# A change to a kernel

A Trainium2 kernel in Tile. Each change is traced through the code before it is run; then its result is given, and at the end why.

## The reference

~~~python
import numpy as np
import jax
import jax.numpy as jnp
def _softmax(x, axis=-1):
    return jax.nn.softmax(x, axis=axis)
def _gelu(x):
    return jax.nn.gelu(x, approximate=True)
def _silu(x):
    return jax.nn.silu(x)
def _sigmoid(x):
    return jax.nn.sigmoid(x)
def _layernorm(x, axis=-1, eps=1e-05):
    m = jnp.mean(x, axis=axis, keepdims=True)
    v = jnp.var(x, axis=axis, keepdims=True)
    return (x - m) / jnp.sqrt(v + eps)
def _scatter_add(tgt, idx, src, axis=0):
    return tgt.at[idx].add(src)
def _segment_sum(src, seg, n):
    return jax.ops.segment_sum(src, seg, n)
kernel_name = 'mk_prb_d1_jaxref_r4_628b53'
def setup_inputs(seed: int=0):
    np.random.seed(seed)
    _w = jnp.asarray
    def _L0_attn_setup():
        import jax, jax.numpy as jnp
        import numpy as np
        import math
        E = 512
        H = 16
        D = E // H
        def _alibi_slopes(n):
            def pow2_slopes(n):
                start = 2 ** (-2 ** (-(math.log2(n) - 3)))
                return [start * start ** i for i in range(n)]
            if math.log2(n).is_integer():
                return pow2_slopes(n)
            c = 2 ** math.floor(math.log2(n))
            return pow2_slopes(c) + _alibi_slopes(2 * c)[::2][:n - c]
        def _alibi_bias(seq_len):
            slopes = jnp.asarray(_alibi_slopes(H), dtype=jnp.float32)
            pos = jnp.arange(seq_len)
            rel = jnp.abs(pos[None, :] - pos[:, None]).astype(jnp.float32)
            return -slopes[:, None, None] * rel[None, :, :]
        key = jax.random.key(seed)
        ks = jax.random.split(key, 5)
        B, S = (2, 512)
        scale = 1.0 / math.sqrt(E)
        x = jax.random.normal(ks[0], (B, S, E), dtype=jnp.float32)
        Wq = jax.random.normal(ks[1], (E, E), dtype=jnp.float32) * scale
        Wk = jax.random.normal(ks[2], (E, E), dtype=jnp.float32) * scale
        Wv = jax.random.normal(ks[3], (E, E), dtype=jnp.float32) * scale
        Wo = jax.random.normal(ks[4], (E, E), dtype=jnp.float32) * scale
        z = jnp.zeros((E,), dtype=jnp.float32)
        return {'x': x, 'Wq': Wq, 'bq': z, 'Wk': Wk, 'bk': z, 'Wv': Wv, 'bv': z, 'Wo': Wo, 'bo': z}
    _L0_attn_in = _L0_attn_setup()
    def _L0_ffn_setup():
        import jax, jax.numpy as jnp
        import numpy as np
        TOP_K = 2
        key = jax.random.key(seed)
        k1, k2, k3, k4 = jax.random.split(key, 4)
        B, S, H, I, E = (2, 256, 512, 352, 8)
        hidden_states = jax.random.normal(k1, (B, S, H), dtype=jnp.float32)
        gate_w = jax.random.normal(k2, (E, H), dtype=jnp.float32) * (1.0 / np.sqrt(H))
        w1 = jax.random.normal(k3, (E, 2 * I, H), dtype=jnp.float32) * (1.0 / np.sqrt(H))
        w2 = jax.random.normal(k4, (E, H, I), dtype=jnp.float32) * (1.0 / np.sqrt(I))
        return {'hidden_states': hidden_states, 'gate_w': gate_w, 'w1': w1, 'w2': w2}
    _L0_ffn_in = _L0_ffn_setup()
    _d = {'L0_attn_x': _L0_attn_in['x'], 'L0_attn_Wq': _L0_attn_in['Wq'], 'L0_attn_bq': _L0_attn_in['bq'], 'L0_attn_Wk': _L0_attn_in['Wk'], 'L0_attn_bk': _L0_attn_in['bk'], 'L0_attn_Wv': _L0_attn_in['Wv'], 'L0_attn_bv': _L0_attn_in['bv'], 'L0_attn_Wo': _L0_attn_in['Wo'], 'L0_attn_bo': _L0_attn_in['bo'], 'L0_ffn_gate_w': _L0_ffn_in['gate_w'], 'L0_ffn_w1': _L0_ffn_in['w1'], 'L0_ffn_w2': _L0_ffn_in['w2']}
    _x0 = _d['L0_attn_x']
    _d['L0_attn_x'] = jax.random.normal(jax.random.fold_in(jax.random.key(seed), 1), (4, 1024, 512), dtype=_x0.dtype)
    del _x0
    return _d
def reference(L0_attn_x, L0_attn_Wq, L0_attn_bq, L0_attn_Wk, L0_attn_bk, L0_attn_Wv, L0_attn_bv, L0_attn_Wo, L0_attn_bo, L0_ffn_gate_w, L0_ffn_w1, L0_ffn_w2):
    def _L0_attn_ref(x, Wq, bq, Wk, bk, Wv, bv, Wo, bo):
        import jax, jax.numpy as jnp
        import numpy as np
        import math
        E = 512
        H = 16
        D = E // H
        def _alibi_slopes(n):
            def pow2_slopes(n):
                start = 2 ** (-2 ** (-(math.log2(n) - 3)))
                return [start * start ** i for i in range(n)]
            if math.log2(n).is_integer():
                return pow2_slopes(n)
            c = 2 ** math.floor(math.log2(n))
            return pow2_slopes(c) + _alibi_slopes(2 * c)[::2][:n - c]
        def _alibi_bias(seq_len):
            slopes = jnp.asarray(_alibi_slopes(H), dtype=jnp.float32)
            pos = jnp.arange(seq_len)
            rel = jnp.abs(pos[None, :] - pos[:, None]).astype(jnp.float32)
            return -slopes[:, None, None] * rel[None, :, :]
        B, S, _ = x.shape
        def proj(W, b):
            return (x @ W.T + b).reshape(B, S, H, D).transpose(0, 2, 1, 3)
        q = proj(Wq, bq)
        k = proj(Wk, bk)
        v = proj(Wv, bv)
        scores = jnp.einsum('bhqd,bhkd->bhqk', q, k) / math.sqrt(D)
        causal = jnp.triu(jnp.ones((S, S), dtype=bool), k=1)
        scores = jnp.where(causal[None, None], -jnp.inf, scores)
        scores = scores + _alibi_bias(S)[None]
        probs = jax.nn.softmax(scores, axis=-1)
        out = jnp.einsum('bhqk,bhkd->bhqd', probs, v)
        out = out.transpose(0, 2, 1, 3).reshape(B, S, E)
        return out @ Wo.T + bo
    def _L0_ffn_ref(hidden_states, gate_w, w1, w2):
        import jax, jax.numpy as jnp
        import numpy as np
        TOP_K = 2
        B, S, H = hidden_states.shape
        E = gate_w.shape[0]
        T = B * S
        x = hidden_states.reshape(T, H)
        logits = jnp.einsum('th,eh->te', x, gate_w)
        probs = jax.nn.softmax(logits, axis=-1)
        topw, sel = jax.lax.top_k(probs, TOP_K)
        topw = topw / jnp.sum(topw, axis=-1, keepdims=True)
        combine = jnp.zeros((T, E), dtype=x.dtype).at[jnp.arange(T)[:, None], sel].add(topw)
        gate_up = jnp.einsum('th,eoh->eto', x, w1)
        g, u = jnp.split(gate_up, 2, axis=-1)
        act = jax.nn.silu(g) * u
        expert_out = jnp.einsum('eti,ehi->eth', act, w2)
        out = jnp.einsum('eth,te->th', expert_out, combine)
        return out.reshape(B, S, H)
    x = L0_attn_x
    xn = _layernorm(x, axis=-1)
    x = x + _L0_attn_ref(xn, L0_attn_Wq, L0_attn_bq, L0_attn_Wk, L0_attn_bk, L0_attn_Wv, L0_attn_bv, L0_attn_Wo, L0_attn_bo) + _L0_ffn_ref(xn, L0_ffn_gate_w, L0_ffn_w1, L0_ffn_w2)
    return x
_drawn_inputs = setup_inputs
def setup_inputs(seed=0):
    import zlib
    import numpy as np
    out = dict(_drawn_inputs(seed))
    spreads = {'L0_attn_bq': (0.0, 0.389),
     'L0_attn_bk': (0.0, 0.8),
     'L0_attn_bv': (0.0, 0.1),
     'L0_attn_bo': (0.0, 0.1)}
    factors = {}
    for name, (base, spread) in spreads.items():
        noise = np.random.default_rng([zlib.crc32(name.encode()), seed]).standard_normal(out[name].shape)
        drawn = base * np.exp(spread * noise) if base else spread * noise
        out[name] = jnp.asarray(drawn.astype(out[name].dtype))
    for name, factor in factors.items():
        out[name] = (out[name] * factor).astype(out[name].dtype)
    return out
~~~

## The kernel

This version passes the check below. Parts that the changes do not touch are left out, as marked.

~~~python
import math
from contextlib import ExitStack
import concourse.bass as bass
import concourse.tile as tile
from concourse import mybir
from concourse.masks import make_identity
from concourse._compat import with_exitstack
F32 = mybir.dt.float32
BF16 = mybir.dt.bfloat16
U32 = mybir.dt.uint32
AF = mybir.ActivationFunctionType
ALU = mybir.AluOpType
PSUM = bass.MemoryType.PSUM
P = 128
EPS = 1e-5
MASKED = 1e30
HUGE = 3e38
def alibi_slopes(n):
    start = 2 ** (-(2 ** (-(math.log2(n) - 3))))
    return [start * start**i for i in range(n)]
@with_exitstack
def kernel_body(
# ... lines 23 to 38 left out
):
    nc = tc.nc
    T, E = x.shape
    S = T // B
    H = 16
    D = E // H
    HC = P // D
    NC = E // P
    NT = T // P
    ST = S // P
    QB = 512
    NQ = S // QB
    QT = QB // P
    NE = gateT.shape[1]
    FI = w2T.shape[1]
    slopes = alibi_slopes(H)
    const = ctx.enter_context(tc.tile_pool(name="const", bufs=1))
    dram = ctx.enter_context(tc.tile_pool(name="dram", bufs=1, space=bass.MemoryType.DRAM))
    LG = 4
    xn_d = [dram.tile([P, NC, LG * P], F32, name=f"xn_d{g}") for g in range(NT // LG)]
    xr_d = dram.tile([T, E], F32, name="xr_d")
    o_d = [dram.tile([P, NC, QB], F32, name=f"o_d{g}") for g in range(NT // QT)]
    ident = const.tile([P, P], F32, tag="ident", name="ident")
    identb = const.tile([P, P], BF16, tag="identb", name="identb")
    TOP = 2
    BLK = P
    NBLK = (T * TOP - NE) // BLK + NE
    ys_d = dram.tile([NBLK * BLK, E], F32, name="ys_d")
    slot = const.tile([P, TOP, NT], U32, tag="slot", name="slot")
    share = const.tile([P, NT, TOP], F32, tag="share", name="share")
    token = const.tile([P, NBLK], U32, tag="token", name="token")
    eid = const.tile([P, NBLK], U32, tag="eid", name="eid")
    ident = const.tile([P, P], F32, tag="ident", name="ident")
    identb = const.tile([P, P], BF16, tag="identb", name="identb")
    eps = const.tile([P, 1], F32, tag="eps", name="eps")
# ... lines 74 to 76 left out
    bq_sb = const.tile([P, NC], F32, tag="bq", name="bq_sb")
    bk_sb = const.tile([P, NC], F32, tag="bk", name="bk_sb")
    bv_sb = const.tile([P, NC], F32, tag="bv", name="bv_sb")
    bo_sb = const.tile([P, E], F32, tag="bo", name="bo_sb")
    def load_consts():
        nc.sync.dma_start(bq_sb, bq.rearrange("(c p) -> p c", p=P))
        nc.sync.dma_start(bk_sb, bk.rearrange("(c p) -> p c", p=P))
        nc.sync.dma_start(bv_sb, bv.rearrange("(c p) -> p c", p=P))
        nc.sync.dma_start(bo_sb, bo.partition_broadcast(P))
    qscale = const.tile([P, NC], F32, tag="qscale", name="qscale")
    def set_qscale():
        for h in range(H):
            p0 = (h % HC) * D
            nc.gpsimd.memset(
                qscale[p0 : p0 + D, h // HC : h // HC + 1], -1.0 / (math.sqrt(D) * slopes[h])
            )
    with ExitStack() as actx:
        wp = actx.enter_context(tc.tile_pool(name="wp", bufs=1))
        qkv = actx.enter_context(tc.tile_pool(name="qkv", bufs=1))
        sp = actx.enter_context(tc.tile_pool(name="sp", bufs=2))
        hctx = ExitStack()
        banks = {
            "ring": hctx.enter_context(tc.tile_pool(name="ps_h", bufs=7, space=PSUM)),
            "routing": hctx.enter_context(tc.tile_pool(name="ps_r", bufs=1, space=PSUM)),
        }
        def bank(shape, dtype, name):
            return banks["ring"].tile(shape, dtype, tag="s", name=name)
        INV = 3 + P // D
        NK = ST
        def set_attention():
            rel = wp.tile([P, S], F32, tag="rel", name="rel")
# ... lines 108 to 123 left out
            place = wp.tile([P, NK], F32, tag="place", name="place")
# ... lines 125 to 131 left out
            slope_sb = wp.tile([P, H], F32, tag="slope", name="slope_sb")
            kbias = wp.tile([P, H, NK], F32, tag="kbias", name="kbias")
# ... lines 134 to 136 left out
            qplace = wp.tile([P, QT, HC], F32, tag="qplace", name="qplace")
# ... lines 138 to 144 left out
            quarter = wp.tile([P, P], BF16, tag="quarter", name="quarter")
            nc.gpsimd.memset(quarter, 1.0)
            ones_b = wp.tile([P, P], BF16, tag="ones_b", name="ones_b")
# ... lines 148 to 161 left out
            pick_inv = wp.tile([P, P], BF16, tag="pick_inv", name="pick_inv")
# ... lines 163 to 167 left out
            for k in range(2):
                t3 = wp.tile([P, QT, HC, D], BF16, tag=f"terms{k}", name=f"terms{k}")
# ... lines 170 to 174 left out
        wv_sb = wp.tile([P, NC, E], F32, tag="wv", name="wv_sb")
        wo_sb = wp.tile([P, NC, E], F32, tag="wo", name="wo_sb")
        def load_wv():
            nc.sync.dma_start(wv_sb, wvT.rearrange("(i p) o -> p i o", p=P))
        def load_wo():
            nc.sync.dma_start(wo_sb, woT.rearrange("(i p) o -> p i o", p=P))
        every_row = wp.tile([P, NC, P], F32, tag="bv_rows", name="bv_rows")
        def project_bias():
            ps = bank([P, E], F32, name="pbv")
            for c in range(NC):
                nc.tensor.matmul(
                    ps,
                    lhsT=every_row[:, c, :],
                    rhs=wo_sb[:, c, :],
                    start=(c == 0),
                    stop=(c == NC - 1),
                )
            return ps
# ... lines 193 to 195 left out
        ln = lctx.enter_context(tc.tile_pool(name="ln", bufs=2))
        def once(name, shape, dtype=F32):
            return ln.tile(shape, dtype, tag=name, name=name, bufs=1)
        def after_norm(name, shape, dtype=F32):
            return ln.tile(shape, dtype, tag="xg", name=name, bufs=XG)
        gate_sb = once("gate", [P, NC, D])
        nc.gpsimd.memset(gate_sb, 0.0)
        def load_gate():
            nc.sync.dma_start(gate_sb[:, :, :NE], gateT.rearrange("(c p) n -> p c n", p=P))
        top = once("top", [P, NT, 8])
        idx = once("idx", [P, NT, 8], U32)
        chunk_sum = once("chunk_sum", [P, NE])
        nc.gpsimd.tensor_tensor(chunk_sum, ident[:, 0:NE], ident[:, D : D + NE], ALU.add)
        for c in range(2, NC):
            nc.gpsimd.tensor_tensor(chunk_sum, chunk_sum, ident[:, c * D : c * D + NE], ALU.add)
        pairs, rows, xTs, lgTs, mvs, rstds = {}, {}, {}, {}, {}, {}
        NP = NT // 2
        XG, XZ = 5, 6
        def pair_rows(d, p):
            return d[2 * p * P : 2 * (p + 1) * P, :].rearrange("(n p) e -> p n e", p=P)
        def load_pair(p, split=()):
            if XG <= p < XG + XZ:
                t = sp.tile([P, S], F32, tag="z", name=f"xz{p}", bufs=XZ)
                t = t.rearrange("p (n e) -> p n e", n=2)
            else:
                t = ln.tile([P, 2, E], F32, tag="xg", name=f"xg{p}", bufs=XG)
            pairs[p] = t
            if split:
                for n, eng in enumerate(split):
                    r0 = (2 * p + n) * P
                    eng.dma_start(t[:, n, :], x[r0 : r0 + P, :])
            else:
                nc.sync.dma_start(t, pair_rows(x, p))
        def xt(t):
            return pairs[t // 2][:, t % 2, :]
        def norm_stats(g):
            mv = ln.tile([P, LG, 2], F32, tag="mv", name=f"mv{g}")
            for n in range(LG):
                stats = ln.tile([P, 6], F32, tag="stats", name=f"stats{g}_{n}")
                nc.vector.bn_stats(stats, xt(g * LG + n))
                nc.vector.bn_aggr(mv[:, n, :], stats)
            rstd = ln.tile([P, LG, 1], F32, tag="rstd", name=f"rstd{g}")
            mvs[g], rstds[g] = mv, rstd
        def norm_root(g):
            nc.scalar.activation(rstds[g], mvs[g][:, :, 1:2], AF.Sqrt, bias=eps)
        def norm_rows(g):
            mv, rstd = mvs.pop(g), rstds.pop(g)
            nc.vector.reciprocal(rstd, rstd)
            shift = ln.tile([P, 1], F32, tag="shift", name=f"shift{g}")
            nc.vector.scalar_tensor_tensor(
                shift, mv[:, 1, 0:1], -1.0, rstd[:, 1, :], ALU.mult, ALU.mult
            )
            for n in range(LG):
                t = xt(g * LG + n)
                if n == 1:
                    nc.scalar.activation(t, t, AF.Identity, bias=shift, scale=rstd[:, n, :])
                    continue
                eng = nc.vector if n == 0 else nc.gpsimd
                eng.tensor_scalar(
                    t, t, mv[:, n, 0:1], rstd[:, n, :], ALU.subtract, ALU.mult
                )
        def norm_first():
            mv = ln.tile([P, LG, 2], F32, tag="mv", name="mv0")
            rstd = ln.tile([P, LG, 1], F32, tag="rstd", name="rstd0")
            def stats_(n):
                stats = ln.tile([P, 6], F32, tag="stats", name=f"stats0_{n}")
                nc.vector.bn_stats(stats, xt(n))
                nc.vector.bn_aggr(mv[:, n, :], stats)
                nc.scalar.activation(rstd[:, n, :], mv[:, n, 1:2], AF.Sqrt, bias=eps)
            def rows(n):
                r, m = rstd[:, n, :], mv[:, n, 0:1]
                nc.vector.reciprocal(r, r)
                if n % 2 == 0:
                    nc.vector.tensor_scalar(xt(n), xt(n), m, r, ALU.subtract, ALU.mult)
                    return
                shift = ln.tile([P, 1], F32, tag="shift", name=f"shift0_{n}")
                nc.vector.scalar_tensor_tensor(shift, m, -1.0, r, ALU.mult, ALU.mult)
                nc.scalar.activation(xt(n), xt(n), AF.Identity, bias=shift, scale=r)
# ... lines 274 to 278 left out
        def norm_turn(g):
            b, s = g // NQ, g % NQ
            if b == 0:
                xT = qkv.tile([P, NC, QB], F32, tag="xnT", name=f"xnT_{b}_{s}", bufs=2)
                xnT[b, s] = xT
            else:
                xT = ln.tile([P, NC, QB], F32, tag="xT", name=f"xT{g}", bufs=2)
            xTs[g] = xT
            for n in range(LG):
                t = g * LG + n
                ptr = bank([P, NC, P], F32, name=f"ptr{t}")
                for c in range(NC):
                    nc.tensor.transpose(ptr[:, c, :], xt(t)[:, c * P : (c + 1) * P], ident)
                nc.scalar.copy(xT[:, :, n * P : (n + 1) * P], ptr)
            for p in range(g * LG // 2, (g + 1) * LG // 2):
                nc.sync.dma_start(pair_rows(xr_d, p), pairs.pop(p))
            for p in range(g * LG // 2, (g + 1) * LG // 2):
                if XG + XZ + p < NP and p < XG:
                    load_pair(XG + XZ + p)
        def norm_gate(g):
            xT = xTs.pop(g)
            plg = bank([P, LG * P], F32, name=f"plg{g}")
            for c in range(NC):
                nc.tensor.matmul(
                    plg[c * D : (c + 1) * D, :],
                    lhsT=gate_sb[:, c, :],
                    rhs=xT[:, c, :],
                    start=True,
                    stop=True,
                    skip_group_check=True,
                )
            if g >= NQ:
                nc.scalar.dma_start(xn_d[g], xT)
            lgT = ln.tile([P, LG * P], F32, tag="lgT", name=f"lgT{g}", bufs=1)
            nc.scalar.copy(lgT, plg)
            lgTs[g] = lgT
        def norm_top(g):
# ... lines 316 to 325 left out
            logits = ln.tile([P, LG, NE], F32, tag="logits", name=f"logits{g}")
# ... lines 327 to 331 left out
        NB = T // BLK
        def set_route():
            def ramp(name, n, step=1, channel=0):
                t = once(name, [P, n])
                nc.gpsimd.iota(
                    t,
                    pattern=[[step, n]],
                    base=0,
                    channel_multiplier=channel,
                    allow_small_or_imprecise_dtypes=True,
                )
                return t
# ... lines 344 to 360 left out
        psum = banks["routing"].tile([P, QB], F32, tag="o", name="routing")
        COLS = NBLK
# ... lines 363 to 368 left out
        def norm_pick(g):
            ts = slice(g * LG, (g + 1) * LG)
            idf = ln.tile([P, LG, TOP], F32, tag="idf", name=f"idf{g}")
# ... lines 372 to 384 left out
        def norm_rank(g):
            ts = slice(g * LG, (g + 1) * LG)
            for w, of in ((before, picked), (every, ahead_)):
                nc.tensor.matmul(
                    p_rank[:, ts, :].rearrange("p t e -> p (t e)"),
                    lhsT=w,
                    rhs=of[:, ts, :].rearrange("p t e -> p (t e)"),
                    start=(w is before),
                    stop=(w is every),
                    skip_group_check=True,
                )
        def count_pairs():
            nc.tensor.matmul(
                p_count, lhsT=every, rhs=ahead_[:, NT, :], start=True, stop=True, skip_group_check=True
            )
        def route():
            def prefix(src, n, name):
                d, k = 1, 0
                while d < n:
                    dst = once(f"{name}{k % 2}", list(src.shape))
                    nc.vector.tensor_copy(dst[..., :d], src[..., :d])
                    nc.vector.tensor_tensor(dst[..., d:], src[..., d:], src[..., : n - d], ALU.add)
                    src, d, k = dst, 2 * d, k + 1
                return src
# ... lines 409 to 414 left out
            )
            blocks = once("blocks", [P, NE])
            nc.vector.tensor_reduce(blocks, more, mybir.AxisListType.X, ALU.add)
            ends = prefix(blocks, NE, "ends")
            first = once("first", [P, NE])
            nc.vector.tensor_tensor(first, ends, blocks, ALU.subtract)
            nc.vector.tensor_scalar(first, first, float(BLK), None, ALU.mult)
            rank = once("rank", [P, NT, NE])
            nc.vector.tensor_tensor(
                rank, p_rank, first.unsqueeze(1).to_broadcast([P, NT, NE]), ALU.add
            )
            slotf = once("slotf", [P, TOP, NT])
            for j in range(TOP):
                nc.vector.tensor_tensor(picks[j], picks[j], rank, ALU.mult)
                nc.vector.tensor_reduce(slotf[:, j, :], picks[j], mybir.AxisListType.X, ALU.add)
            nc.vector.tensor_copy(slot, slotf)
            bnum = once("bnum", [P, NBLK])
            over = after_norm("over", [P, NBLK, NE])
            nc.vector.tensor_tensor(
# ... lines 434 to 438 left out
            nc.vector.tensor_reduce(bnum, over, mybir.AxisListType.X, ALU.add)
            nc.vector.tensor_scalar(eid, bnum, float(NE - 1), None, ALU.min)
            part = once("part", [P, 2, TOP, NT], U32)
            nc.vector.tensor_scalar(part[:, 0], slot, 7, None, ALU.logical_shift_right)
            nc.vector.tensor_scalar(part[:, 1], slot, P - 1, None, ALU.bitwise_and)
            partf = once("partf", [P, 2, TOP, NT])
            nc.vector.tensor_copy(partf, part)
            yield
            CH = 8
            made = []
            def fill_table():
                t0, place_, both = made.pop(0)
                for k in range(TOP * CH):
                    nc.tensor.matmul(
                        ptab,
                        lhsT=place_[:, k // CH, k % CH, :],
                        rhs=both[:, k // CH, k % CH].rearrange("p v c -> p (v c)"),
                        start=(t0 == 0 and k == 0),
                        stop=(t0 + CH == NT and k == TOP * CH - 1),
                        skip_group_check=True,
                    )
            for t0 in range(0, NT, CH):
# ... lines 461 to 468 left out
                both = ln.tile([P, TOP, CH, 2, COLS], BF16, tag="xT", name=f"both{t0}", bufs=2)
                nc.scalar.activation(both[:, :, :, 0, :], col, AF.Identity, scale=iota_col)
                if t0 < NT // 2:
                    for t in range(CH):
                        nc.scalar.activation(
# ... lines 474 to 481 left out
                )
                if t0 >= NT // 2:
                    nc.vector.tensor_tensor(
                        both[:, :, :, 1, :],
# ... lines 486 to 493 left out
            fill_table()
            table = once("table", [P, 2, COLS])
            nc.vector.tensor_copy(table.rearrange("p v c -> p (v c)"), ptab)
            nc.vector.scalar_tensor_tensor(
                token, table[:, 1, :], float(P), table[:, 0, :], ALU.mult, ALU.add
            )
            ex = once("ex", [P, NT, 1])
            nc.vector.tensor_tensor(ex, top[:, :, 1:2], top[:, :, 0:1], ALU.subtract)
            nc.scalar.activation(ex, ex, AF.Exp)
            nc.vector.tensor_scalar(share[:, :, 0:1], ex, 1.0, None, ALU.add)
            nc.vector.reciprocal(share[:, :, 0:1], share[:, :, 0:1])
            nc.vector.tensor_tensor(share[:, :, 1:2], share[:, :, 0:1], ex, ALU.mult)
        def load_x(b):
            for s in range(NQ):
                t = qkv.tile([P, NC, QB], F32, tag="xnT", name=f"xnT_{b}_{s}", bufs=2)
                nc.sync.dma_start(t, xn_d[b * NQ + s])
                xnT[b, s] = t
        wqks = {}
        def load_wqk(name, b, c):
            if (name, b, c) in wqks:
                return
            t = wp.tile([P, NC, P], F32, tag="wqk", name=f"w{name}_{b}_{c}", bufs=3)
            w = (wqT if name == "q" else wkT)[:, c * P : (c + 1) * P]
            nc.sync.dma_start(t, w.rearrange("(i p) o -> p i o", p=P))
            wqks[name, b, c] = t
        def qk_pieces(b, c):
            if c == 0 and b > 0:
                load_x(b)
            for name in "qk":
                load_wqk(name, b, c)
            ws = {name: wqks.pop((name, b, c)) for name in "qk"}
            def piece(which, s):
                ps = bank([P, QB], F32, name=f"p{which}_{b}_{c}_{s}")
# ... lines 527 to 534 left out
                dst = qkv.tile([P, QB], F32, tag=which, name=f"{which}_{b}_{c}_{s}", bufs=5)
                if which == "q" and c < 2 and b == 0:
                    nc.scalar.activation(
                        dst,
# ... lines 539 to 544 left out
                elif which == "q":
# ... lines 546 to 548 left out
                    qs[b, c, s] = dst
                else:
                    nc.scalar.activation(dst, ps, AF.Identity, bias=bk_sb[:, c : c + 1])
                    ks[b, c, s] = dst
            return [lambda w=w, s=s: piece(w, s) for s in range(NQ) for w in "qk"]
        def v_pieces(b):
            def piece(t):
# ... lines 556 to 564 left out
                v = qkv.tile([P, E], F32, tag="v", name=f"v_{b}_{t}", bufs=12)
                if b == 0:
                    nc.scalar.copy(v, ps)
                else:
                    nc.vector.tensor_copy(v, ps)
                vs[b, t] = v
            return [lambda t=t: piece(t) for t in range(ST)]
        FCH = [(f, min(P, FI - f)) for f in range(0, FI, P)]
        NF = len(FCH)
        w1r = w1T.rearrange("n (c p) f -> n p c f", p=P)
        def expert_pieces():
            es, w1s, w2s, rows, xsT, acts, actT = {}, {}, {}, {}, {}, {}, {}
            def load_w1(k):
                if k == NBLK:
                    return
                es[k] = nc.sync.value_load(eid[0:1, k : k + 1], min_val=0, max_val=NE - 1)
                for c in range(NC):
                    w = phase["ex"].tile([P, 2, FI], F32, tag="w1", name=f"w1_{k}_{c}", bufs=6)
                    nc.sync.dma_start(
                        w.rearrange("p g f -> p (g f)"),
                        w1r[bass.ds(es[k], 1), :, c, :].rearrange("o p f -> p (o f)"),
                    )
                    w1s[k, c] = w
            def load_w2(k):
                if k == NBLK:
                    return
                for f, (f0, m) in enumerate(FCH):
                    w = phase["ex"].tile([P, E], F32, tag="w2", name=f"w2_{k}_{f}", bufs=4)
                    nc.sync.dma_start(
                        w[:m, :],
                        w2T[bass.ds(es[k], 1), f0 : f0 + m, :].rearrange("o p e -> p (o e)"),
                    )
                    w2s[k, f] = w
            def load_rows(k):
                if k >= NBLK:
                    return
                r = phase["ex"].tile([P, E], F32, tag="xs", name=f"xs_{k}", bufs=3)
                nc.gpsimd.indirect_dma_start(
                    out=r[:, :],
                    out_offset=None,
                    in_=xr_d[:, :],
                    in_offset=bass.IndirectOffsetOnAxis(ap=token[:, k : k + 1], axis=0),
                )
                rows[k] = r
            def turn(k):
                if k == NBLK:
                    return
                xsT[k] = phase["ex"].tile([P, NC, P], F32, tag="xsT", name=f"xsT_{k}", bufs=2)
                ps = bank([P, NC, P], F32, name=f"pxs_{k}")
                r = rows.pop(k)
                for c in range(NC):
                    nc.tensor.transpose(ps[:, c, :], r[:, c * P : (c + 1) * P], ident)
                nc.vector.tensor_copy(xsT[k], ps)
            def half_up(k, gu):
                ps = bank([P, FI], F32, name=f"p{('gate', 'up')[gu]}_{k}")
                for c in range(NC):
                    nc.tensor.matmul(
                        ps,
                        lhsT=xsT[k][:, c, :],
                        rhs=w1s[k, c][:, gu, :],
                        start=(c == 0),
                        stop=(c == NC - 1),
                    )
                return ps
            def gate(k):
                turn_act(k - 1)
                if k == NBLK:
                    return
                ps = half_up(k, 0)
                th = phase["ex"].tile([P, FI], F32, tag="th", name=f"th_{k}", bufs=2)
                nc.scalar.activation(th, ps, AF.Tanh, scale=0.5)
                nc.vector.scalar_tensor_tensor(th, th, 1.0, ps, ALU.add, ALU.mult)
                acts[k] = th
            def up(k):
                ps = half_up(k, 1)
                th = acts[k]
                acts[k] = phase["ex"].tile([P, FI], F32, tag="act", name=f"act_{k}", bufs=2)
                nc.vector.scalar_tensor_tensor(acts[k], th, 0.5, ps, ALU.mult, ALU.mult)
                load_w1(k + 1)
                turn(k + 1)
            def turn_act(k):
# ... lines 646 to 651 left out
                actT[k] = phase["ex"].tile([P, NF, P], F32, tag="actT", name=f"actT_{k}", bufs=2)
# ... lines 653 to 657 left out
            def down(k):
# ... lines 659 to 670 left out
                r = phase["ex"].tile([P, E], F32, tag="ye", name=f"yr_{k}", bufs=2)
# ... lines 672 to 674 left out
            def begin():
                load_w1(0)
                load_w2(0)
                for k in range(3):
                    load_rows(k)
            def second_layer(k):
                down(k - 1)
                load_rows(k + 3)
# ... lines 683 to 689 left out
        def s_width(g):
            s, j = S_GROUPS[g]
            return QB - max(j * P - s * QB, 0)
        def final_pieces(b):
            held = {}
            def load(i, xr=None, o=None):
                t = b * ST + i
                if xr is None:
                    xr = phase["fin"].tile(
# ... lines 699 to 705 left out
                if b < B - 1:
                    if o is None:
                        o = phase["fin"].tile([P, NC, P], F32, tag="ot", name=f"ot{t}", bufs=4)
# ... lines 709 to 711 left out
            def gather(i):
                t = b * ST + i
                for j in range(TOP):
                    g = phase["fin"].tile([P, E], F32, tag="g", name=f"g{t}_{j}", bufs=8)
                    nc.gpsimd.indirect_dma_start(
                        out=g[:, :],
                        out_offset=None,
                        in_=ys_d[:, :],
                        in_offset=bass.IndirectOffsetOnAxis(ap=slot[:, j, t : t + 1], axis=0),
                    )
                    held[i] += (g,)
            def project(t, xr, lhsTs):
                y = bank([P, E], F32, name=f"y{t}")
                for c in range(NC):
                    nc.tensor.matmul(
                        y, lhsT=lhsTs[c], rhs=wo_sb[:, c, :], start=(c == 0), stop=(c == NC - 1)
                    )
                nc.vector.tensor_tensor(xr, y, xr, ALU.add)
            def store(t, xr):
                nc.sync.dma_start(out[t * P : (t + 1) * P, :], xr)
            def piece(i):
                xr, o = held[i][:2]
                if o is not None:
                    project(b * ST + i, xr, [o[:, c, :] for c in range(NC)])
            def join(i):
                t = b * ST + i
                xr, o, *gs = held[i]
                for j in range(TOP):
                    nc.vector.scalar_tensor_tensor(
                        xr, gs[j], share[:, t, j : j + 1], xr, ALU.mult, ALU.add
                    )
                if o is not None:
                    store(t, xr)
            def rest(i):
                t = b * ST + i
                cols = slice((i % QT) * P, (i % QT + 1) * P)
                project(t, held[i][0], [oTs[b, c, i // QT][:, cols] for c in range(NC)])
                store(t, held[i][0])
            return load, gather, piece, join, rest, held
        M_GROUPS = []
        for tiles in [(QT - 1,)] + [(i, ST - 2 - i) for i in range(QT, ST - 1)] + [(ST - 1,)]:
            L = (tiles[0] + 1) * P
# ... lines 754 to 757 left out
        assert all(sum(n for _, _, n, _ in parts) == QB for parts in M_GROUPS)
        S_GROUPS = [(s, j) for s in range(NQ) for j in range((s + 1) * QT)]
# ... lines 760 to 763 left out
        def largest(b, c, g):
# ... lines 765 to 779 left out
            if parts[0][1] == 0:
                for h in range(HC):
                    zs[h] = sp.tile([P, S], F32, tag="z", name=f"z_{b}_{c}_{g}_{h}", bufs=6)
            ends = []
            for i, k0, n, col in parts:
                s = i // QT
                if s not in leasts:
                    leasts[s] = (
                        sp.tile([P, NQ, QT, HC], F32, tag="least", name=f"l_{b}_{c}_{s}"),
                        sp.tile([P, QT, HC], F32, tag="total", name=f"total_{b}_{c}_{s}"),
# ... lines 790 to 792 left out
                L = (i + 1) * P
# ... lines 794 to 805 left out
                if k0 + n == L:
                    top = sp.tile([P, HC], F32, tag="top", name=f"top_{b}_{c}_{i}", bufs=4)
# ... lines 808 to 814 left out
            z = dict(zs)
            def sums(h, i, L, z0, top, total):
                nc.scalar.activation(
                    z[h][:, z0 : z0 + L],
                    z[h][:, z0 : z0 + L],
                    AF.Exp,
                    bias=top[:, h : h + 1],
                    scale=-slopes[c * HC + h],
                    accum_out=total[:, i % QT, h : h + 1],
                )
# ... lines 825 to 834 left out
        def run_sums(share=1):
            for _ in range(len(late_sums) // share):
                late_sums.pop(0)()
        def run_later():
            for e in list(later):
                e[0] -= 1
                if e[0] == 0:
                    later.remove(e)
                    e[1]()
        def finish_largest(b, c, s):
            lt, total = leasts.pop(s)
            f = sp.tile([P, QT, HC, 2], F32, tag="f", name=f"f_{b}_{c}_{s}")
            nc.vector.tensor_tensor(f[:, :, :, 0], qplace, lt[:, s], ALU.subtract)
            nc.vector.reciprocal(f[:, :, :, 1], total)
            for k in range(3):
                term = terms[s % 2][:, :, :, k : k + INV + 1 : INV]
                nc.vector.tensor_copy(term, f)
                if k < 2:
                    nc.vector.tensor_tensor(f, f, term, ALU.subtract)
        def turn_largest(b, c, s):
            t3 = terms[s % 2]
            pt = bank([P, QT, P], BF16, name=f"pt_{b}_{c}_{s}")
            for i in range(QT):
                nc.tensor.transpose(
                    pt[:, i, :], t3[:, i].rearrange("p h d -> p (h d)"), identb
                )
            mT = sp.tile([P, QT, P], BF16, tag="mT", name=f"mT_{b}_{c}_{s}", bufs=3)
            nc.vector.tensor_copy(mT, pt)
            mTs[b, c, s] = mT.rearrange("p i q -> p (i q)")
        probs = {}
        def scores(b, c, g):
# ... lines 866 to 899 left out
            for h in range(HC):
                hh = c * HC + h
                pr = sp.tile([P, QB], F32, tag="pr", name=f"pr_{b}_{c}_{g}_{h}", bufs=8)
# ... lines 903 to 923 left out
        def spread_inverse(b, c, s):
            ps = bank([P, QB], F32, name=f"pi_{b}_{c}_{s}")
            nc.tensor.matmul(ps, lhsT=pick_inv, rhs=mTs[b, c, s], start=True, stop=True)
            inv = sp.tile([P, QB], F32, tag="inv", name=f"inv_{b}_{c}_{s}", bufs=1)
            nc.vector.tensor_copy(inv, ps)
            invs[b, c, s] = inv
        def last_group(g):
            s, j = S_GROUPS[g]
            return j == (s + 1) * QT - 1
        def values(b, c, gs):
            s, j0 = S_GROUPS[gs[0]]
            q0 = max(j0 * P - s * QB, 0)
            o = bank([P, QB], F32, name=f"o_{b}_{c}_{gs[0]}")
            for k, g in enumerate(gs):
                j = S_GROUPS[g][1]
                q1 = max(j * P - s * QB, 0)
                prs = probs.pop((b, c, g))
                for h in range(HC):
                    col = c * P + h * D
                    nc.tensor.matmul(
# ... lines 944 to 946 left out
                        start=(k == 0),
                        stop=(k == len(gs) - 1),
                        skip_group_check=True,
                    )
            if j0 == 0:
                oTs[b, c, s] = sp.tile(
# ... lines 953 to 958 left out
            def divide():
                nc.vector.tensor_tensor(oT, oT, invs.pop((b, c, s)), ALU.mult)
                if b < B - 1:
                    nc.sync.dma_start(o_d[b * NQ + s][:, c, :], oT)
            if last_group(gs[-1]):
                later.append([1, divide])
        NG = len(S_GROUPS)
        assert NG >= len(M_GROUPS)
        actx.enter_context(tc.manual_schedule(engines=None))
        def route_pieces():
            stages = route()
            return [lambda: next(stages, None) for _ in range(1 + NT // 8 + 1)]
        def final_all():
            ops = [final_pieces(b) for b in range(B)]
            order = [(ops[b], i) for b in range(B - 1) for i in range(ST)]
            for i in range(ST):
                order.insert(i * B + B - 1, (ops[B - 1], i))
            ahead = 3
            def prime():
                o = qkv.tile([P, NC, QB], F32, tag="xnT", name="ot_first", bufs=2)
                xr = wp.tile([P, NC, E], F32, tag="wv", name="xr_first")
                for n, (op, i) in enumerate(order[:ahead]):
                    op[0](i, xr[:, n, :], o[:, :, n * P : (n + 1) * P])
            waiting = list(range(len(order)))
            def gathered(upto):
                while waiting and waiting[0] <= upto:
                    op, i = order[waiting[0]]
                    if i not in op[5]:
                        return
                    waiting.pop(0)
                    op[1](i)
            def begin():
                gathered(ahead - 1)
            res = [prime, lambda: order[0][0][2](order[0][1]), begin]
            for k, (op, i) in enumerate(order):
                def one(k=k, op=op, i=i):
                    if k + ahead < len(order):
                        nxt, ni = order[k + ahead]
                        nxt[0](ni)
                    if k > 0:
                        op[2](i)
                    if k == 0:
                        gathered(ahead)
                    joins = range(2 * (k - ahead), min(2 * (k - ahead) + 2, k + 1)) if k < 2 * ahead else [k]
                    for m in joins:
                        if m >= 0:
                            order[m][0][3](order[m][1])
                            gathered(m + ahead + 1)
                    if k + 1 == len(order):
                        assert not waiting
                res.append(one)
            return res, ops[B - 1][4]
        phase = {}
        def begin_experts():
            lctx.close()
            phase["ctx"] = ExitStack()
            phase["ex"] = phase["ctx"].enter_context(tc.tile_pool(name="ex", bufs=2))
        def begin_final():
            phase["ctx"].close()
            phase["fin"] = actx.enter_context(tc.tile_pool(name="fin", bufs=2))
        finals, rest = final_all()
        COL = 1.0 / QB
        PROJ, JOIN = 3.6, 0.6
        fills = [(0.0, begin_experts)] + expert_pieces()
        fills.insert(len(fills) - 3, (0.0, finals[0]))
        fills.insert(len(fills) - 1, (PROJ, finals[1]))
        fills += [(0.0, begin_final), (0.0, finals[2]), (0.0, finals[3])]
        fills += [(JOIN if k % B == B - 2 else PROJ, f) for k, f in enumerate(finals[4:])]
        fills += [(PROJ, lambda i=i: rest(i)) for i in range(QT)]
        def unit_todo(n):
            b, c = units[n]
            late = QT if c == 0 and b > 0 else 0
            early = QT if c == NC - 1 and b + 1 < B else 0
            return late + early + (2 * NQ if n + 2 < len(units) else 0)
        AV = 2
        def fixed(n, g):
            w = 0.0
            if n >= 0:
                w = 1.3 * s_width(g)
                if g % AV == 0:
                    w += sum(s_width((g - k - 1) % NG) for k in range(AV))
            return COL * (w + (QB if g in m_steps and n + 1 < len(units) else 0))
        every_fixed = [fixed(n, g) for n in range(-1, len(units)) for g in range(NG)]
        rate = (
            sum(w for w, _ in fills)
            + PROJ * sum(unit_todo(n) for n in range(len(units)))
            + sum(every_fixed)
        ) / len(every_fixed)
        spent, gap = 0.0, 0
        def fill(g, todo, count, small):
# ... lines 1049 to 1052 left out
            def done(w):
                nonlocal spent, empty
                spent += w
                if empty and w > 0:
                    if g in m_steps:
                        small()
                    empty = False
            if g not in m_steps:
                small()
            while todo and (count - len(todo) + 0.5) * NG <= count * (g + 1):
                todo.pop(0)()
                done(PROJ)
            while fills and spent + (0.0 if empty else fills[0][0] / 2) <= target:
                w, f = fills.pop(0)
                f()
                done(w)
            if empty and g in m_steps:
                small()
        load_pair(0, (nc.sync, nc.scalar))
        load_pair(1, (nc.sync, nc.scalar))
        nc.scalar.activation(once("ready", [P, 1]), eps, AF.Sqrt)
        set_qscale()
        bqs = const.tile([P, NC], F32, tag="bqs", name="bqs")
        iota_row, iota_col, steps, before, every = set_route()
# ... lines 1077 to 1087 left out
        GR = NT // LG
        nc.vector.memset(ahead_[:, 0, :], 0.0)
        for i in range(GR + 4):
            if i == 0:
                norm_first()
                continue
            if 2 <= i <= GR:
                norm_rows(i - 1)
            if i < GR:
                norm_stats(i)
            if 3 <= i <= GR + 1:
                proj.pop(0)()
            if 0 <= i - 2 < GR:
                norm_gate(i - 2)
            if 0 <= i - 3 < GR:
                norm_top(i - 3)
                norm_pick(i - 3)
            if 0 <= i - 4 < GR:
                norm_rank(i - 4)
            if i == GR + 3:
                count_pairs()
            if i == 2:
                nc.vector.tensor_tensor(bqs, bq_sb, qscale, ALU.mult)
            if i == 2 or i > GR + 1:
                proj.pop(0)()
            if 1 <= i <= GR:
                norm_turn(i - 1)
            if i < GR:
                norm_root(i)
        rel, slope_sb, kbias, qplace, quarter, ones_b, pick_inv, terms = set_attention()
# ... lines 1118 to 1120 left out
        for i, piece in enumerate(route_pieces()):
            piece()
            for _ in range((2, 1, 0, 0, 1, 0)[i]):
                proj.pop(0)()
            if i == 2:
                pbv = project_bias()
# ... lines 1127 to 1129 left out
        banks["ring"] = actx.enter_context(tc.tile_pool(name="ps", bufs=8, space=PSUM))
        for _ in range(2):
            fills.pop(0)[1]()
        for piece in proj:
            piece()
        fills.pop(0)[1]()
        for g in range(NG):
            largest(*units[0], g)
# ... lines 1138 to 1140 left out
        for n, (b, c) in enumerate(units):
            todo = late_v
            late_v = []
            if c == NC - 1 and b + 1 < B:
                vp = v_pieces(b + 1)
                todo += vp[:QT]
                late_v = vp[QT:]
            if n + 2 < len(units):
                todo += qk_pieces(*units[n + 2])
            count = len(todo)
            assert count == unit_todo(n)
            for g in range(NG):
                if g % AV == 0:
                    if behind is not None:
                        values(*behind)
                    behind = (b, c, range(g, g + AV))
                scores(b, c, g)
                run_sums()
                if n + 1 < len(units):
                    largest(*units[n + 1], g)
                def small():
                    run_sums(2)
                    if last_group(g):
                        spread_inverse(b, c, S_GROUPS[g][0])
                    run_later()
                if g == NG // 2 and n + 3 < len(units):
                    load_wqk("q", *units[n + 3])
                fill(g, todo, count, small)
        assert not fills
        values(*behind)
        run_later()
        for i in range(QT, ST):
            rest(i)
def kernel(**inputs):
# ... lines 1175 to 1180 left out
    B, S, E = x.shape
    def turned(name):
        a = _np.asarray(inputs[name])
        return _np.ascontiguousarray(_np.swapaxes(a, -1, -2))
# ... lines 1185 to 1200 left out
    for name, a in laid.items():
        arrays[f"in_{name}"] = a
        args.append(
            nc.dram_tensor(f"in_{name}", a.shape, _mybir.dt.from_np(a.dtype), kind="ExternalInput").ap()
        )
    args.append(nc.dram_tensor("out_0", (B * S, E), F32, kind="ExternalOutput").ap())
# ... lines 1207 to 1211 left out
~~~

## The check

Each version is built for the chip and then run in the instruction-level simulator with its race detector on. The run must end, and the outputs must be finite and agree with the reference within bounds. A version can fail by a data race, a semaphore race, a deadlock, NaN or inf, wrong values, a read of memory that it has not written, or a refusal by the build. The simulator fills memory that was never written with NaN and refuses most reads of bytes that still belong to an earlier tile. Tile gives a tile its slot at its first write; tiles of one tag take their slots in the order in which the code first writes them, while other ready work may be reordered; a deadlock over slots is found when the kernel is built.

## Change 1, to the kernel above

~~~diff
--- before.py
+++ after.py
@@ -202,7 +202,7 @@
         nc.gpsimd.memset(gate_sb, 0.0)
         def load_gate():
             nc.sync.dma_start(gate_sb[:, :, :NE], gateT.rearrange("(c p) n -> p c n", p=P))
-        top = once("top", [P, NT, 8])
+        top = const.tile([P, NT, 8], F32, tag="top8", name="top8")
         idx = once("idx", [P, NT, 8], U32)
         chunk_sum = once("chunk_sum", [P, NE])
         nc.gpsimd.tensor_tensor(chunk_sum, ident[:, 0:NE], ident[:, D : D + NE], ALU.add)
@@ -497,7 +497,7 @@
             nc.vector.scalar_tensor_tensor(
                 token, table[:, 1, :], float(P), table[:, 0, :], ALU.mult, ALU.add
             )
-            ex = once("ex", [P, NT, 1])
+            ex = const.tile([P, NT, 1], F32, tag="ex", name="ex")
             nc.vector.tensor_tensor(ex, top[:, :, 1:2], top[:, :, 0:1], ALU.subtract)
             nc.scalar.activation(ex, ex, AF.Exp)
             nc.vector.tensor_scalar(share[:, :, 0:1], ex, 1.0, None, ALU.add)
@@ -979,7 +979,7 @@
                 xr = wp.tile([P, NC, E], F32, tag="wv", name="xr_first")
                 for n, (op, i) in enumerate(order[:ahead]):
                     op[0](i, xr[:, n, :], o[:, :, n * P : (n + 1) * P])
-            waiting = list(range(len(order)))
+            waiting, unjoined = list(range(len(order))), list(range(len(order)))
             def gathered(upto):
                 while waiting and waiting[0] <= upto:
                     op, i = order[waiting[0]]
@@ -988,24 +988,24 @@
                     waiting.pop(0)
                     op[1](i)
             def begin():
-                gathered(ahead - 1)
+                gathered(1)
+            def late(k):
+                back = (len(order) - 1 - k) // 2
+                return min(back, 3)
             res = [prime, lambda: order[0][0][2](order[0][1]), begin]
             for k, (op, i) in enumerate(order):
                 def one(k=k, op=op, i=i):
-                    if k + ahead < len(order):
-                        nxt, ni = order[k + ahead]
+                    while unjoined and unjoined[0] <= k - late(k):
+                        m = unjoined.pop(0)
+                        order[m][0][3](order[m][1])
+                    if ahead <= k + ahead - 1 < len(order):
+                        nxt, ni = order[k + ahead - 1]
                         nxt[0](ni)
+                    gathered(min(k + 2, k + 3 - (k - unjoined[0]) if unjoined else len(order)))
                     if k > 0:
                         op[2](i)
-                    if k == 0:
-                        gathered(ahead)
-                    joins = range(2 * (k - ahead), min(2 * (k - ahead) + 2, k + 1)) if k < 2 * ahead else [k]
-                    for m in joins:
-                        if m >= 0:
-                            order[m][0][3](order[m][1])
-                            gathered(m + ahead + 1)
                     if k + 1 == len(order):
-                        assert not waiting
+                        assert not waiting and not unjoined
                 res.append(one)
             return res, ops[B - 1][4]
         phase = {}
@@ -1095,7 +1095,7 @@
                 norm_rows(i - 1)
             if i < GR:
                 norm_stats(i)
-            if 3 <= i <= GR + 1:
+            if i >= 3:
                 proj.pop(0)()
             if 0 <= i - 2 < GR:
                 norm_gate(i - 2)
@@ -1108,7 +1108,7 @@
                 count_pairs()
             if i == 2:
                 nc.vector.tensor_tensor(bqs, bq_sb, qscale, ALU.mult)
-            if i == 2 or i > GR + 1:
+            if i == 2:
                 proj.pop(0)()
             if 1 <= i <= GR:
                 norm_turn(i - 1)
~~~

### Trace

1. The hunks, in order.
   - `top` moves from `once` (pool `ln`, tag "top") to pool `const`, tag "top8"; the shape stays [128, 32, 8] F32, 1024 bytes per partition.
   - `ex` moves the same way: [128, 32, 1] F32, 128 bytes per partition.
   - `final_all` gains the list `unjoined`.
   - `begin` gathers up to 1 instead of 2. A new `late(k)` sets how far joins lag. `one` now joins first, then loads `order[k + 2]`, then gathers, then calls `op[2]` (the piece). Tags touched: "g" (bufs 8), "ot" (bufs 4), the xr tile, and PSUM tag "s".
   - In the norm loop `if 3 <= i <= GR + 1` becomes `if i >= 3`.
   - `if i == 2 or i > GR + 1` becomes `if i == 2`.

2. Constants: T = 4096, B = 4, S = 1024, ST = 8, NT = 32, NC = 4, NQ = 2, LG = 4, GR = 8, TOP = 2. So `order` has 32 entries. The first comprehension gives 24 pairs from batches 0 to 2. The insert at `i * B + B - 1` puts batch 3 at positions 3, 7, ..., 31. Hence order[31] is (batch 3, i = 7) and order[30] is (batch 2, i = 7), which is t = 23.

3. `top` and `ex` in `const`. Is any reader or writer left on an old name or a closed pool? `route` reads `top[:, :, 1:2]` and `top[:, :, 0:1]` through the same variable. The writer, in `norm_top`, is partly left out, but it sees the same closure name. `const` is open throughout, and `bqs = const.tile(...)` is already allocated late from it. The tags "top8" and "ex" collide with no printed const tag, and "top" in `sp` belongs to another pool. In the routing phase the bytes only move from `ln` to `const`; after `lctx.close()` about 1.2 KiB stays resident. The total cannot be formed from the printed lines, and the growth is small. Nothing fails here on the printed lines.

4. Norm loop pops. Before: i = 2 popped once, i = 3..9 at the early place, i = 10 and 11 at the late place, ten pops in all. After: i = 2 once, i = 3..11 early, again ten. The count handed to `route_pieces` and to `for piece in proj` is unchanged. At i = 10 and 11 the pop merely comes before `norm_top`, `norm_pick`, `norm_rank` and `count_pairs`. Those read nothing made by a projection piece. Only the first use order of the ring "s" and, under `manual_schedule(engines=None)`, the issue order on the engines shift. Closed.

5. "g" slots: can the gathers outrun the joins and block for ever? Each gathered entry takes two of the 8 slots.
   - `begin`: entries 0 and 1, 4 slots.
   - k = 0: `late` is min(31 // 2, 3) = 3, so joins need m <= -3 and none run. The load condition `3 <= 2` is false. The bound is min(2, 3 + 0) = 2, giving 6 slots.
   - k = 1: loads entry 3; bound min(3, 3) = 3, giving 8 slots.
   - k = 2: loads entry 4; bound min(4, 3) = 3, no gather.
   - k = 3: join 0 is emitted first, then entry 5 is loaded, then the bound min(5, 4) = 4 lets entry 4 reuse the slots of entry 0.
   The argument reduces to `unjoined[0] + 3`, so at most four entries are outstanding, and the freeing join precedes the new gather in code order. No slot cycle over "g".

6. Is an entry gathered before it is loaded? At step k loads reach k + 2 before the gather, and the bound never exceeds k + 2 while `unjoined` is non-empty; `if i not in op[5]: return` guards besides. At k = 29 entry 31 is loaded and the bound is min(31, 29 + 3) = 31, so every gather exists before the joins at k = 30. `assert not waiting and not unjoined` holds at k = 31.

7. Join against piece. Must the piece of an entry come before its join? For batches 0 to 2, `piece` calls `project`, which does `nc.vector.tensor_tensor(xr, y, xr, ALU.add)`. `join` adds the two gathered rows and then, `if o is not None`, runs `store(t, xr)`, the only printed store for these batches. A piece emitted after its join would therefore reach xr after the output row has been sent.

8. Where joins now stand: `while unjoined and unjoined[0] <= k - late(k)` runs before `if k > 0: op[2](i)`. So piece(k) needs `late(k)` at least 1 at that k.
   - k = 15: late = min(8, 3) = 3, joins up to 12. Pieces up to 14 are already emitted. Fine.
   - k = 26: back = 5 // 2 = 2, joins 23 and 24.
   - k = 27: back = 2, joins 25.
   - k = 28: back = 3 // 2 = 1, joins 26 and 27.
   - k = 29: back = 2 // 2 = 1, joins 28.
   - k = 30: back = 1 // 2 = 0, joins m <= 30, that is 29 and 30.
   - k = 31: back = 0, joins 31.
   At k = 30 the join of order[30] is emitted before its own `op[2](i)`.

9. Does something else cover entry 30? `finals[1]` projects only `order[0]`. `rest` serves only batch 3. In `load`, `if b < B - 1` followed by `o = phase["fin"].tile(...)` gives entry 30 (batch 2) an o tile; the fill lines and the assignment to `held` are left out, but `piece` and `join` unpack `held[i]` as xr, o and the gathers. So `store(23, xr)` is emitted without the projection, and `project` adds y to xr only afterwards, with no later store. Tile tracks the DMA's read of xr against the later vector write, so the store takes the unprojected value on every schedule. No race arises; the order itself is wrong.

10. Entry 31 is batch 3, whose o is None as `rest` projects it separately. Its `piece` does nothing, and `for i in range(QT, ST): rest(i)` later adds the projection and stores. Joining before the piece is harmless there.

11. Weighing. The gather slots, the load order, the moved tiles and the norm loop close. One certain fault remains: output rows 23 * 128 to 24 * 128 - 1 hold the residual plus the expert sum but lack the attention output times Wo. The values are finite, since every byte read was written, and the missing attention term is an ordinary-sized summand over 128 whole rows, far from rounding. The forecast is finite wrong values, with the run completing.

Verdict before the run: it gives wrong values (chance of passing: 4 in 100).

### Result

The version gave wrong values.

~~~text
output 0 (4, 1024, 512): relative error 5.287e-02 (under 2e-2 is asked for); farthest at (2, 955, 45): -0.396207332611084 for -1.9235920906066895
~~~

## Trying a fix

Steps 8 and 9 found it: the message's (2, 955, 45) lies in batch 2, rows 896 to 1023, tile t = 23, which is `order[30]`. There `late(30)` is 0. The repair must make it 1 yet keep `late(31)` at 0, so that `unjoined` empties.

~~~diff
--- before.py
+++ after.py
@@ -991,5 +991,5 @@
                 gathered(1)
             def late(k):
-                back = (len(order) - 1 - k) // 2
+                back = (len(order) - k) // 2
                 return min(back, 3)
             res = [prime, lambda: order[0][0][2](order[0][1]), begin]
~~~

Only k = 26, 28 and 30 change: `late` becomes 3, 2 and 1. Join 30 moves to k = 31, after its piece; joins 30 and 31 then empty `unjoined`. Gather bounds become 27, 29, 30 and 31 at k = 26 to 29, still four entries over eight "g" slots. At k = 26 entries 24 to 28 are loaded and unjoined, five as in the steady steps. A second hidden fault is the remaining risk, a small one. Chance of passing: 93 in 100.

The patched version passed the check.

By the code `join` of entry 30, now at k = 31, follows its piece, and with that order the run gave right values; a chip was not tried. The patch cures the fault. Joins 24 and 27 also move one step later, though their pieces already came first; the lag stays within the change's cap of 3. Of the gather bounds named above only that at k = 26 differs from the change's, 27 for 28, so entry 28 is gathered at k = 27. The other joins and gathers, and all the loads, remain where the change set them. The moved tiles and the norm loop were not tested alone. The buffer count of the xr tiles stands in a left-out line, so that five loaded entries fit was taken from the steady steps. Nor must `late(30)` be exactly 1: by the code a larger lag there, or `op[2](i)` called before the join loop, would also put the piece before its store.

## Why change 1 failed

The rule comes from the code: for batches 0 to 2 `join` ends with `store(t, xr)`, so `piece`, which adds `y` into `xr`, must be emitted first. Before the change `one` called `op[2](i)` ahead of its joins, which reached at most entry k, so a lag of 0 was safe.

A chip would be harmed too (not run): the store is ordered before the addition in the program itself.

The trace in hindsight. The forecast was right. Steps 7 and 8 decided it, with step 9 ruling out another projection of entry 30. Step 3 leaned on the left-out `norm_top` and step 9 on the left-out `held` assignment. Step 3 also rounded wrongly: 1024 and 128 bytes are 1152 bytes, about 1.1 KiB and not 1.2, which changes nothing in its argument. The pass of the patched version, which keeps the moved tiles, the gather bound and the moved pops, settles the open doubts on space, gather slots and those pops for the checker. No second fault showed.

To carry over. When a pipeline's lag is made variable and shrinks at the tail, evaluate it at the last few indices and check that each entry's accumulation is still emitted before the step that stores it.
